# A change to a kernel

A Trainium2 kernel in raw Bass. Each change is traced through the code before it is run; then its result is given, and at the end why.

## The inputs

From the reference program:

~~~python
kernel_name = 'mk_metaformer_d1_conv_nchw128_r2_260359'
_drawn_inputs = setup_inputs
def setup_inputs(seed: int=0):
    np.random.seed(seed)
    _w = jnp.asarray
    def _rec_inputs():
        import jax
        import jax.numpy as jnp
        _gk = jax.random.key(seed)
        x = -0.0001636 + 1 * jax.random.normal(jax.random.fold_in(_gk, 1), (16, 64, 112, 112), jnp.float32)
        return x
    x = _rec_inputs()
    def _L0_conv_setup():
        import jax, jax.numpy as jnp
        import numpy as np
        key = jax.random.key(seed)
        k1, k2, k3 = jax.random.split(key, 3)
        B, C, H, W = (16, 64, 112, 112)
        x = jax.random.normal(k1, (B, C, H, W), dtype=jnp.float32)
        fan_in = 2 * 3 * 3
        bound = 1.0 / np.sqrt(fan_in)
        conv_w = jax.random.uniform(k2, (1, 2, 3, 3), jnp.float32, -bound, bound)
        conv_b = jax.random.uniform(k3, (1,), jnp.float32, -bound, bound)
        return {'x': x, 'conv_w': conv_w, 'conv_b': conv_b}
    _L0_conv_all = _L0_conv_setup()
    _L0_conv_in = {k: v for k, v in _L0_conv_all.items() if k in ('conv_w', 'conv_b')}
    del _L0_conv_all
    def _L0_ffn_setup():
        import jax, jax.numpy as jnp
        import numpy as np
        B, N, D, C, E, K = (8, 4096, 64, 64, 8, 2)
        key = jax.random.key(seed)
        k0, k1, k2 = jax.random.split(key, 3)
        x = jax.random.normal(k0, (B, N, D), dtype=jnp.float32)
        router_w = jax.random.normal(k1, (D, E), dtype=jnp.float32) * 0.05
        router_b = jnp.zeros((E,), dtype=jnp.float32)
        expert_w = jax.random.normal(k2, (E, D, C), dtype=jnp.float32) * (1.0 / np.sqrt(D))
        expert_b = jnp.zeros((E, C), dtype=jnp.float32)
        return {'x': x, 'router_w': router_w, 'router_b': router_b, 'expert_w': expert_w, 'expert_b': expert_b}
    _L0_ffn_all = _L0_ffn_setup()
    _L0_ffn_in = {k: v for k, v in _L0_ffn_all.items() if k in ('router_w', 'router_b', 'expert_w', 'expert_b')}
    del _L0_ffn_all
    return {'x': x, 'L0_conv_conv_w': _L0_conv_in['conv_w'], 'L0_conv_conv_b': _L0_conv_in['conv_b'], 'L0_ffn_router_w': _L0_ffn_in['router_w'], 'L0_ffn_router_b': _L0_ffn_in['router_b'], 'L0_ffn_expert_w': _L0_ffn_in['expert_w'], 'L0_ffn_expert_b': _L0_ffn_in['expert_b']}
def setup_inputs(seed=0):
    import zlib
    import numpy as np
    out = dict(_drawn_inputs(seed))
    spreads = {'L0_ffn_router_b': (0.0, 0.1), 'L0_ffn_expert_b': (0.0, 0.1)}
    factors = {}
    for name, (base, spread) in spreads.items():
        noise = np.random.default_rng([zlib.crc32(name.encode()), seed]).standard_normal(out[name].shape)
        drawn = base * np.exp(spread * noise) if base else spread * noise
        out[name] = jnp.asarray(drawn.astype(out[name].dtype))
    for name, factor in factors.items():
        out[name] = (out[name] * factor).astype(out[name].dtype)
    return out
~~~

## The kernel

This version passes the check below. Parts that the changes do not touch are left out, as marked.

~~~python
from contextlib import ExitStack
import numpy as np
import concourse.bass as bass
from concourse import mybir
F32 = mybir.dt.float32
BF16 = mybir.dt.bfloat16
F16 = mybir.dt.float16
ALU = mybir.AluOpType
ACT = mybir.ActivationFunctionType
AX = mybir.AxisListType
B, CH, H, W = 16, 64, 112, 112
E = 8
P = 128
PAIRS = B // 2
ROWS = 8
STEPS = H // ROWS
TOK = ROWS * W
HALF = TOK // 2
GRP = 2
NGRP = ROWS // GRP
KT = E // 2
UNITS = 2 * KT
LN = 2 * E + 4
T1N = P + LN
XA = 7
EARLY = 6
QN = 2 * E + 2
SR = 3 * 2 * QN
QG, QB, QA, QM = 0, E, 2 * E, 2 * E + 1
EPS1, EPS2 = 1e-6, 1e-5
BIG = 1e30
def constant_arrays():
    f = np.zeros((P, 2 * P + 2 + 3 * W + E), np.float32)
    for b in range(2):
        lo = b * CH
        f[lo:lo + CH, lo:lo + CH] = np.eye(CH) - 1.0 / CH
        f[lo:lo + CH, P + b] = 1.0 / CH
    o = P + 2
    for kw in range(3):
        for w_out in range(W):
            w_in = w_out + kw - 1
            if 0 <= w_in < W:
                f[w_in, o + kw * W + w_out] = 1.0
    o += 3 * W
    f[:, o:o + E] = np.arange(E, 0, -1)
    o += E
    for part in range(3):
        for b in range(2):
            f[part * 2 * QN + b * QN + QM, o + b * CH:o + (b + 1) * CH] = -1.0
    g = np.zeros((P, (UNITS + 1) * P + P), np.float32)
    for part in range(3):
        for b in range(2):
            row = part * 2 * QN + b * QN
            for k in range(KT):
                for e in range(2):
                    lo = (2 * k + b) * P + e * CH
                    g[row + QG + 2 * k + e, lo:lo + CH] = 1.0
            g[row + QA, UNITS * P + b * CH:UNITS * P + (b + 1) * CH] = 1.0
    g[:, (UNITS + 1) * P:] = np.eye(P)
    return f, g
def gated_expert_program(nc, x, conv_w, conv_b, router_w, router_b, expert_w, expert_b, const_f, const_g, out):
    xv = x.rearrange("(q b) c h w -> q (b c) (h w)", b=2)
    ov = out.rearrange("(q b) c h w -> q (b c) (h w)", b=2)
    with ExitStack() as ctx:
        def sb(name, shape, dt=F32):
            return ctx.enter_context(nc.sbuf_tensor(name, shape, dt))
        def ps(name, shape, dt=F32):
            return ctx.enter_context(nc.psum_tensor(name, shape, dt))
        def sem(name):
            return ctx.enter_context(nc.semaphore(name))
        cf = sb("cf", [P, 2 * P + 2 + 3 * W + E])
        cg = sb("cg", [P, (UNITS + 2) * P], BF16)
        gx = sb("gx", [P, UNITS, TOK])
        gx_flat = gx[:, :, :].rearrange("p a t -> p (a t)")
        centre = cf[:, 0:P]
        mean_cols = cf[:, P:P + 2]
        shift = [cf[0:W, P + 2 + kw * W:P + 2 + (kw + 1) * W] for kw in range(3)]
        prio_c = P + 2 + 3 * W
        prio_in = cf[0:W, prio_c:prio_c + E]
        bias_c = prio_c + E
        bias_base = cf[0:SR, bias_c:bias_c + P]
        cg_load = gx_flat[:, 0:(UNITS + 2) * P]
        wst = gx_flat[:, (UNITS + 2) * P:(UNITS + 2) * P + KT * CH]
        ident = cg[0:W, (UNITS + 1) * P:(UNITS + 1) * P + W]
        rhs1 = sb("rhs1", [P, T1N])
        wr = sb("wr", [P, 2 * E])
        wc = sb("wc", [P, KT * CH])
        bh = sb("bh", [SR, P], F16)
        bl = sb("bl", [SR, P], F16)
# ... lines 90 to 95 left out
        xa = sb("xa", [P, XA, TOK])
        xsq = sb("xsq", [W, 2, 2, 2 * ROWS, CH])
        tree = sb("tree", [W, 2 * ROWS * (CH - 2)])
        early_l = sb("early_l", [W, EARLY * ROWS, LN])
        early_s = sb("early_s", [W, 2, EARLY * ROWS * 2])
        logit_mean = sb("logit_mean", [W, H, LN])
        stats = sb("stats", [W, 2, 2 * H])
        pooled = sb("pooled", [W, 2, 2, H + 2])
        std = sb("std", [W, 2 * H])
# ... lines 105 to 133 left out
        ot = sb("ot", [P, 2, TOK])
        gb = ps("gb", [P, 4, 512])
        moe = ps("moe", [P, 2, 512])
        t1 = ps("t1", [P, 512])
        misc = ps("misc", [P, 512])
        misc16 = misc[:, :].bitcast(BF16)
        ld_first = sem("ld_first")
        ld_const = sem("ld_const")
        ld_bias = sem("ld_bias")
        setup_pe = sem("setup_pe")
        setup_dve = sem("setup_dve")
# ... lines 145 to 149 left out
        centred = sem("centred")
        centred_out = sem("centred_out")
# ... lines 152 to 154 left out
        joined = sem("joined")
        b_act = sem("b_act")
        b_dve = sem("b_dve")
# ... lines 158 to 163 left out
        turned = sem("turned")
# ... lines 165 to 168 left out
        a1_out = sem("a1_out")
# ... lines 170 to 172 left out
        FIRST_LOADS, LOADS, BIAS_LOADS = 3 * 16, 5 * 16, 6 * 16
        POOL_SETUP = 1 + 1 + 6 * 5 + 1 + 1 + 2
        def at(r, first, per, n):
            return (r - first) * per + n if isinstance(r, int) else r * per + (n - first * per)
        def due(count):
            return not isinstance(count, int) or count > 0
        def a_at(r, per_step, step, n):
            return at(r, 0, per_step * STEPS, per_step * step + n)
        def b_at(r, per_round, n):
            return at(r, 1, per_round, n)
        def c_at(r, per_step, step, n):
            return at(r, 2, per_step * STEPS, per_step * step + n)
        def slot_at(r, first, step, add):
            return at(r, first, add * STEPS // 2, add * (step // 2 + 1))
        B_DVE, B_POOL, B_ACT, JOINS, LEVELS = 30, 8, 6, 2, 6
        def first_pair(r):
            return isinstance(r, int) and r == 2
        def follows(step, n, Bp, C):
            return C if step + n < STEPS else Bp
        def splits(step, Bp, C):
            if Bp and not C:
                return (STEPS, STEPS + 1) if step == STEPS - 2 else ()
            return (step + 2,) if follows(step, 2, Bp, C) else ()
        def centre_banks(r, C):
            if C:
                return [t1]
            return [t1, moe[:, 0, :], moe[:, 1, :]] + ([misc] if r == 0 else [])
        def centre_bank(r, step, g, C):
            banks = centre_banks(r, C)
            return banks[(NGRP * step + g) % len(banks)]
        def logits_at(step):
            return (early_l, step * ROWS) if step < EARLY else (logit_mean, step * ROWS)
        def stats_at(step):
            n = step % STEPS
            return (early_s if n < EARLY else stats), slice(2 * ROWS * n, 2 * ROWS * (n + 1))
        q_tokens = q[:, :, :].rearrange("w h (b k) -> w (h b) k", b=2)
        by_image = "w (h b) -> w b h"
        def wide(v):
            return v[:, :].unsqueeze(2).to_broadcast([W, 2 * H, E])
        prios = prio[:, :].unsqueeze(1).to_broadcast([W, 2 * H, E])
        def router(eng, r, step, late):
            def own(n):
                if due(count := b_at(r, B_POOL, n)):
                    eng.wait_ge(b_pool, count)
            if (step, late) == (3, True):
                if due(count := b_at(r, B_DVE, 12)):
                    eng.wait_ge(b_dve, count)
                own(0)
                eng.tensor_tensor(lg[:, :, :].rearrange("w (h b) e -> w h b e", b=2),
                                  logit_mean[:, :, 0:2 * E].rearrange("w h (b e) -> w h b e", b=2),
                                  rho[:, :].rearrange("w (h b) -> w h b", b=2).unsqueeze(3)
                                  .to_broadcast([W, H, 2, E]), ALU.mult).then_inc(b_pool, 1)
                own(1)
                eng.tensor_tensor(lg[:, :, :], lg[:, :, :],
# ... lines 227 to 255 left out
        @block.sync
        def _(sp):
            sp.dma_start(cf[:, :], const_f).then_inc(ld_first, 16)
            sp.wait_ge(setup_dve, 1)
            sp.dma_start(wr[0:CH, 0:E], router_w).then_inc(ld_first, 16)
            sp.dma_start(wr[CH:P, E:2 * E], router_w).then_inc(ld_first, 16)
            def load_a(pair, step):
                src = xv[bass.ds(pair, 1), :, step * TOK:(step + 1) * TOK].rearrange("a p t -> p (a t)")
                sp.dma_start(xa[:, step % XA, :], src).then_inc(ld_xa[step % XA], 16)
            def load_c(pairs, step):
                sl = step % 2
                pair = pairs[2] if step < STEPS else pairs[1]
# ... lines 268 to 274 left out
            def store(pairs, step):
                pair = pairs[2] if step >= 0 else pairs[3]
                n = step % STEPS
                dst = ov[bass.ds(pair, 1), :, n * TOK:(n + 1) * TOK].rearrange("a p t -> p (a t)")
                sp.dma_start(dst, ot[:, step % 2, :]).then_inc(stored[step % 2], 16)
            def loads_a(r, pair, steps):
                for step in steps:
                    if due(count := a_at(r, NGRP, step - XA + 1, 0)):
                        sp.wait_ge(centred, count)
                    load_a(pair, step)
            def body(r, A, Bp, C):
                pairs = [r - n if isinstance(r, int) else sp.snap(r - n) for n in range(4)]
                lead = 2 if C else XA - 1
                for step in range(STEPS):
                    if A:
                        first = (2 if isinstance(r, int) and r == 0 else 0) if step == 0 else step + lead
                        loads_a(r, pairs[0], range(first, min(step + lead + 1, STEPS)))
                    stores = C and not (first_pair(r) and step == 0)
                    if stores:
                        if due(count := c_at(r, 2, step - 1, 2)):
                            sp.wait_ge(final, count)
                    if follows(step, 1, Bp, C):
                        load_c(pairs, step + 1)
                    if stores:
                        store(pairs, step - 1)
# ... lines 300 to 325 left out
            for sl in range(2):
                sp.wait_ge(stored[sl], 16 * PAIRS * STEPS // 2)
        @block.tensor
        def _(pe):
            pe.wait_ge(ld_first, FIRST_LOADS)
            pe.matmul(gb[:, 1, 0:2 * E], centre, wr[:, :], start=True, stop=True)
            pe.matmul(gb[:, 2, 0:2], centre, mean_cols, start=True, stop=True).then_inc(setup_pe, 1)
            pe.wait_ge(setup_dve, 2)
            def centre_rows(r, step, g, C):
                if g == 0:
                    if due(count := at(r, 0, STEPS // XA * 16, (step // XA + 1) * 16)):
                        pe.wait_ge(ld_xa[step % XA], count)
                if due(count := a_at(r, NGRP, step, g + 1 - len(centre_banks(r, C)))):
                    pe.wait_ge(centred_out, count)
                bank = centre_bank(r, step, g, C)
                for j in range(GRP):
                    row = g * GRP + j
                    last = pe.matmul(bank[0:W, j * T1N:(j + 1) * T1N], xa[:, step % XA, row * W:(row + 1) * W],
                                     rhs1[:, :], start=True, stop=True)
                last.then_inc(centred, 1)
            def turn(r, step, Bp, C):
                if due(count := c_at(r, 1, step, 1)):
                    pe.wait_ge(part3, count)
                if due(count := c_at(r, 2, step - 1, 2)):
                    pe.wait_ge(a1_out, count)
                if Bp and (step == 3 or not C):
                    if due(count := b_at(r, B_ACT, 2)):
                        pe.wait_ge(b_act, count)
                for j in range(ROWS):
                    last = pe.transpose(misc16[0:SR, j * W:(j + 1) * W],
                                        parts[:, step % 2, j, :, :].rearrange("w a c -> w (a c)"), ident)
                last.then_inc(turned, 1)
            def spread_unit(r, step, u):
                if u >= UNITS:
                    step, u = step + 1, u - UNITS
                if u == 0:
                    if due(count := c_at(r, 1, step, 1)):
                        pe.wait_ge(s_ready, count)
                if due(count := c_at(r, UNITS, step, u - 1)):
                    pe.wait_ge(scaled, count)
                for c in range(2):
                    last = pe.matmul(gb[:, 2 * (u % 2) + c, 0:HALF], cg[0:SR, u * P:(u + 1) * P],
                                     s[:, step % 2, c * HALF:(c + 1) * HALF], start=True, stop=True)
                last.then_inc(spread, 1)
            def spread_a1(r, step, c):
                if c == 0:
                    if due(count := c_at(r, 1, step, 1)):
                        pe.wait_ge(s_ready, count)
                else:
                    if due(count := c_at(r, 2, step, c)):
                        pe.wait_ge(a1_out, count)
                pe.matmul(misc[:, 0:HALF], cg[0:SR, UNITS * P:(UNITS + 1) * P],
                          s[:, step % 2, c * HALF:(c + 1) * HALF], start=True, stop=True).then_inc(a1_spread, 1)
            def biases(r, step, c):
                if due(count := c_at(r, 2, step - 1, c + 1)):
                    pe.wait_ge(final, count)
                for n, w in enumerate((bh, bl)):
                    pe.matmul(moe[:, c, 0:HALF], w[:, :], s[:, step % 2, c * HALF:(c + 1) * HALF],
                              start=(n == 0), stop=False, skip_group_check=True)
            def experts(r, step, k, c):
                if c == 0:
                    if due(count := c_at(r, UNITS, step, 2 * k + 2)):
                        pe.wait_ge(scaled, count)
                for b in range(2):
                    last = pe.matmul(moe[b * CH:(b + 1) * CH, c, 0:HALF], wc[:, k * CH:(k + 1) * CH],
                                     gx[:, 2 * k + b, c * HALF:(c + 1) * HALF],
                                     start=False, stop=(k == KT - 1), skip_group_check=True)
                last.then_inc(mixed, 1)
            def convolve(r, C):
                if due(count := b_at(r, B_DVE, 3)):
                    pe.wait_ge(b_dve, count)
                if C:
                    if due(count := c_at(r, 2, 2, 2)):
                        pe.wait_ge(a1_out, count)
                for n in range(6):
                    ch, kh = n // 3, n % 3
                    last = pe.matmul(misc[0:W, 0:2 * H].rearrange("w (b h) -> w b h", b=2), band[:, n, :],
                                     pooled[:, ch, :, kh:kh + H], start=(n == 0), stop=(n == 5))
                last.then_inc(convolved, 1)
            def body(r, A, Bp, C):
                if first_pair(r):
                    spread_unit(r, 0, 2)
                    spread_unit(r, 0, 3)
                for step in range(STEPS):
                    ahead = follows(step, 1, Bp, C)
                    if ahead:
                        turn(r, step + 1, Bp, C)
                    for k in range(KT):
                        if A and k == 0:
                            centre_rows(r, step, 0, C)
                        if C:
                            if k == 0:
                                biases(r, step, 0)
                            experts(r, step, k, 0)
                        if Bp and not C and step == STEPS - 1 and k < 2:
                            spread_unit(r, STEPS, k)
                        if A and k > 0 and not C:
                            centre_rows(r, step, k, C)
                        if C:
                            if k < KT - 2 or ahead:
                                spread_unit(r, step, 2 * k + 4)
                            if k == 0:
                                biases(r, step, 1)
                            experts(r, step, k, 1)
                        if ahead and k in (1, 2):
                            spread_a1(r, step + 1, k - 1)
                        if Bp and step == 1 and k == KT - 1:
                            convolve(r, C)
                        if C and (k < KT - 2 or ahead):
                            spread_unit(r, step, 2 * k + 5)
                        if A and C and k < KT - 1:
                            centre_rows(r, step, k + 1, C)
            body(0, True, False, False)
            pe.wait_ge(ld_const, LOADS)
            pe.matmul(gb[:, 0, 0:KT * CH], centre, wst, start=True, stop=True).then_inc(setup_pe, 1)
            pe.wait_ge(setup_pool, POOL_SETUP)
            pe.wait_ge(setup_dve, 3)
            body(1, True, True, False)
            body(2, True, True, True)
            with pe.Fori(3, PAIRS) as r:
                body(r, True, True, True)
            body(PAIRS, False, True, True)
            body(PAIRS + 1, False, False, True)
        @block.vector
        def _(dve):
            dve.memset(wr[:, :], 0.0).then_inc(setup_dve, 1)
            dve.memset(eps[:, 0:1], EPS1)
            dve.memset(eps[:, 1:2], EPS2)
            dve.wait_ge(ld_first, FIRST_LOADS)
            dve.tensor_copy(rhs1[:, 0:P], centre)
            dve.tensor_copy(rhs1[:, P + 2 * E:T1N - 2], mean_cols)
            dve.wait_ge(setup_pe, 1)
            dve.tensor_copy(rhs1[:, P:P + 2 * E], gb[:, 1, 0:2 * E])
            dve.tensor_copy(rhs1[:, T1N - 2:T1N], gb[:, 2, 0:2]).then_inc(setup_dve, 1)
            def channel_max(r, step):
                if due(count := a_at(r, NGRP, step, NGRP)):
                    dve.wait_ge(centred_out, count)
                to, cols = stats_at(step)
                dve.tensor_reduce(to[:, 0, cols], xsq[:, step % 2, 0, :, :], AX.X, ALU.max).then_inc(maxed, 1)
            def channel_sums(r, step):
                if due(count := a_at(r, 1, step, 1)):
                    dve.wait_ge(squared, count)
                to, cols = stats_at(step)
                dve.tensor_reduce(to[:, 1, cols], xsq[:, step % 2, 1, :, :], AX.X, ALU.add).then_inc(summed, LEVELS)
# ... lines 470 to 481 left out
            def finish(r, step, c):
                sl = step % 2
                if c == 0:
                    if due(count := c_at(r, 1, step, 1)):
                        dve.wait_ge(scaled_x, count)
                    if due(count := slot_at(r, 2, step - 2, 16)):
                        dve.wait_ge(stored[sl], count)
                if due(count := c_at(r, 2 * KT, step, 2 * KT - 1 + c)):
                    dve.wait_ge(mixed, count)
                cols = slice(c * HALF, (c + 1) * HALF)
                dve.tensor_tensor(ot[:, sl, cols], moe[:, c, 0:HALF], tt[:, sl, cols], ALU.add).then_inc(final, 1)
            def halve_keys(own, n):
                own(n)
                dve.tensor_tensor(half_key[:, :, :], key[:, :, 0:4], key[:, :, 4:8], ALU.max).then_inc(b_dve, 1)
            def largest_key(own, n):
                own(n + 1)
                dve.tensor_tensor(quarter_key[:, :, :], half_key[:, :, 0:2], half_key[:, :, 2:4], ALU.max) \
                   .then_inc(b_dve, 1)
                own(n + 2)
                dve.tensor_tensor(key_max[:, :], quarter_key[:, :, 0], quarter_key[:, :, 1], ALU.max) \
                   .then_inc(b_dve, 1)
            def gate(r, step, place):
                def own(n):
                    if due(count := b_at(r, B_DVE, n)):
                        dve.wait_ge(b_dve, count)
# ... lines 507 to 513 left out
                elif (step, place) == (1, 5):
# ... lines 515 to 517 left out
                    dve.tensor_tensor(pooled[:, 0, :, 1:H + 1], stats[:, 0, :].rearrange(by_image, b=2),
                                      r1[:, :].rearrange(by_image, b=2), ALU.mult).then_inc(b_dve, 1)
                    dve.tensor_tensor(pooled[:, 1, :, 1:H + 1],
                                      logit_mean[:, :, 2 * E + 2:LN].rearrange("w h b -> w b h"),
                                      r1[:, :].rearrange(by_image, b=2), ALU.mult).then_inc(b_dve, 1)
                elif (step, place) == (2, 4):
                    if due(count := b_at(r, B_ACT, 2)):
# ... lines 525 to 528 left out
                elif (step, place) == (2, 6):
                    dve.reciprocal(v2[:, second], sg[:, second]).then_inc(b_dve, 1)
                    own(5)
                    dve.tensor_tensor(av[:, :], v2[:, :], r1[:, :], ALU.mult).then_inc(b_dve, 1)
                elif (step, place) == (2, 7):
                    own(6)
                    dve.tensor_scalar(ap1[:, :], av[:, :], 1.0, None, ALU.add).then_inc(b_dve, 1)
                    dve.tensor_tensor(am[:, :].rearrange("w (h b) -> w h b", b=2),
                                      av[:, :].rearrange("w (h b) -> w h b", b=2),
                                      logit_mean[:, :, 2 * E:2 * E + 2], ALU.mult).then_inc(b_dve, 1)
                elif (step, place) == (3, 0):
                    own(8)
                    dve.tensor_tensor(sg[:, :], ap1[:, :], ap1[:, :], ALU.mult).then_inc(b_dve, 1)
                    own(9)
                    dve.tensor_tensor(v2[:, :], sg[:, :], stats[:, 1, :], ALU.mult).then_inc(b_dve, 1)
                elif (step, place) == (3, 5):
                    if due(count := b_at(r, B_ACT, 3)):
# ... lines 546 to 623 left out
            def reduce_channels(r, step, A, Bp, C):
                if (Bp and step == 0) or (A and step > 0):
                    if step == 1:
                        if due(count := at(r, 0, JOINS, 0)):
                            dve.wait_ge(joined, count)
                    channel_max(r, step - 1)
                    if not C and (step == 0 or not Bp):
                        channel_sums(r, step - 1)
            def body(r, A, Bp, C):
                for step in range(STEPS):
                    if Bp and not C:
                        router(dve, r, step, False)
                    for u in range(UNITS):
                        if C:
                            scale_unit(r, step, u)
                            if u in (1, 2) and not (first_pair(r) and step == 0):
                                finish(r, step - 1, u - 1)
                        if u == 3:
                            reduce_channels(r, step, A, Bp, C)
                        if Bp:
                            gate(r, step, u)
                    if Bp and not C:
                        router(dve, r, step, True)
# ... lines 647 to 657 left out
                finish(PAIRS + 1, STEPS - 1, c)
        @block.scalar
        def _(act):
            act.wait_ge(setup_dve, 2)
            def centred_to_sbuf(r, step, g, C):
                sl = step % 2
                if g == 0:
                    if due(count := a_at(r, LEVELS, step - 1, 0)):
                        act.wait_ge(summed, count)
                    if due(count := a_at(r, 1, step - 1, 0)):
                        act.wait_ge(maxed, count)
                if due(count := a_at(r, NGRP, step, g + 1)):
                    act.wait_ge(centred, count)
                src = centre_bank(r, step, g, C)[0:W, 0:GRP * T1N].rearrange("w (j n) -> w j n", j=GRP)
                act.activation(xsq[:, sl, 0, 2 * GRP * g:2 * GRP * (g + 1), :]
                               .rearrange("w (j b) c -> w j (b c)", b=2), src[:, :, 0:P], ACT.Copy)
                if step >= EARLY and g == 0:
                    if due(count := b_at(r, B_POOL, 1)):
                        act.wait_ge(b_pool, count)
                to, row = logits_at(step)
                row += g * GRP
                act.activation(to[:, row:row + GRP, :], src[:, :, P:T1N], ACT.Copy).then_inc(centred_out, 1)
            def square(r, step):
                if due(count := a_at(r, NGRP, step, NGRP)):
                    act.wait_ge(centred_out, count)
                act.activation(xsq[:, step % 2, 1, :, :], xsq[:, step % 2, 0, :, :], ACT.Square) \
                   .then_inc(squared, 1)
            def part_one(r, step):
                n = step % STEPS
                if due(count := c_at(r, 1, step - 2, 1)):
                    act.wait_ge(turned, count)
                if step >= STEPS:
                    if due(count := b_at(r, B_POOL, B_POOL)):
                        act.wait_ge(b_pool, count)
                    if due(count := b_at(r, B_DVE, B_DVE)):
                        act.wait_ge(b_dve, count)
                act.activation(parts[:, step % 2, :, 0, :], q[:, n * ROWS:(n + 1) * ROWS, :], ACT.Copy) \
                   .then_inc(part1, 1)
            def part_two(r, step):
                if due(count := c_at(r, 1, step, 1)):
                    act.wait_ge(rest1, count)
                act.activation(parts[:, step % 2, :, 1, :], res[:, step % 2, :, :], ACT.Copy).then_inc(part2, 1)
            def turned_to_sbuf(r, step):
                if due(count := c_at(r, 1, step, 1)):
                    act.wait_ge(turned, count)
                if due(count := c_at(r, 2 * KT, step - 2, 2 * KT)):
                    act.wait_ge(mixed, count)
                act.activation(s[:, step % 2, :], misc16[0:SR, 0:TOK], ACT.Copy).then_inc(s_ready, 1)
            def a1_to_sbuf(r, step, c):
                if due(count := c_at(r, 2, step, c + 1)):
                    act.wait_ge(a1_spread, count)
                if c == 0:
                    if due(count := c_at(r, 1, step - 2, 1)):
                        act.wait_ge(scaled_x, count)
                act.activation(a1s[:, step % 2, c * HALF:(c + 1) * HALF], misc[:, 0:HALF], ACT.Copy) \
                   .then_inc(a1_out, 1)
            def join_early(r):
# ... lines 715 to 720 left out
                if due(count := a_at(r, NGRP, EARLY, 0)):
                    act.wait_ge(centred_out, count)
                act.activation(stats[:, :, 0:EARLY * ROWS * 2], early_s[:, :, :], ACT.Copy).then_inc(joined, 1)
                act.activation(logit_mean[:, 0:EARLY * ROWS, :], early_l[:, :, :], ACT.Copy).then_inc(joined, 1)
            def gate(r, step):
                if step == 0:
                    if due(count := a_at(r, LEVELS, 0, 0)):
                        act.wait_ge(summed, count)
                    if due(count := at(r, 0, JOINS, 0)):
                        act.wait_ge(joined, count)
                    act.activation(std[:, :], stats[:, 1, :], ACT.Sqrt, bias=eps[:, 0:1], scale=1.0 / CH) \
                       .then_inc(b_act, 1)
                elif step == 1:
                    if due(count := b_at(r, 1, 1)):
                        act.wait_ge(convolved, count)
                    act.activation(ex[:, :].rearrange(by_image, b=2),
                                   misc[0:W, 0:2 * H].rearrange("w (b h) -> w b h", b=2),
                                   ACT.Exp, bias=ncb[:, :], scale=-1.0).then_inc(b_act, 1)
                elif step == 3:
                    if due(count := b_at(r, B_DVE, 10)):
                        act.wait_ge(b_dve, count)
                    act.activation(std[:, :], v2[:, :], ACT.Sqrt, bias=eps[:, 1:2], scale=1.0 / CH) \
                       .then_inc(b_act, 1)
                elif step == 6:
                    if due(count := b_at(r, B_DVE, 17)):
                        act.wait_ge(b_dve, count)
                    act.activation(ge[:, :, :], wide(key_max), ACT.Copy).then_inc(b_act, 1)
                elif step == 8:
                    if due(count := b_at(r, B_DVE, 20)):
                        act.wait_ge(b_dve, count)
                    act.activation(ex[:, :], top[:, :], ACT.Exp).then_inc(b_act, 1)
                elif step == 10:
                    if due(count := b_at(r, B_DVE, 27)):
                        act.wait_ge(b_dve, count)
                    act.activation(ge[:, :, :], wide(key_max), ACT.Copy).then_inc(b_act, 1)
            def body(r, A, Bp, C):
                for step in range(STEPS):
                    if follows(step, 1, Bp, C):
                        turned_to_sbuf(r, step + 1)
                    if A and step == 0:
                        if due(count := at(r, 0, JOINS, 0)):
                            act.wait_ge(joined, count)
                    if A:
                        centred_to_sbuf(r, step, 0, C)
                    for n in splits(step, Bp, C):
                        part_one(r, n)
                    if Bp and step in (3, 6, 8, 10):
                        gate(r, step)
                    for g in range(1, NGRP):
                        if A:
                            centred_to_sbuf(r, step, g, C)
                        if g < 3 and follows(step, 1, Bp, C):
                            a1_to_sbuf(r, step + 1, g - 1)
                        if g == 1:
                            for n in splits(step, Bp, C):
                                part_two(r, n)
                        if Bp and (step, g) == (0, 2):
                            gate(r, step)
                    if Bp and step == 1:
                        gate(r, step)
                    if A:
                        square(r, step)
                        if step == 11:
                            join_early(r)
# ... lines 785 to 795 left out
            def link(ins):
                done[0] += 1
                ins.then_inc(setup_pool, 1)
                pool.wait_ge(setup_pool, done[0])
# ... lines 800 to 831 left out
            def rest_one(r, step):
                n = step % STEPS
                if due(count := c_at(r, 1, step, 1)):
                    pool.wait_ge(part1, count)
                if due(count := c_at(r, 1, step - 2, 1)):
                    pool.wait_ge(part3, count)
                pool.tensor_tensor(res[:, step % 2, :, :], q[:, n * ROWS:(n + 1) * ROWS, :],
                                   parts[:, step % 2, :, 0, :], ALU.subtract).then_inc(rest1, 1)
            def part_three(r, step):
                if due(count := c_at(r, 1, step, 1)):
                    pool.wait_ge(part2, count)
                pool.tensor_tensor(parts[:, step % 2, :, 2, :], res[:, step % 2, :, :],
                                   parts[:, step % 2, :, 1, :], ALU.subtract).then_inc(part3, 1)
# ... lines 845 to 853 left out
            def body(r, A, Bp, C):
                for step in range(STEPS):
                    for n in splits(step, Bp, C):
                        rest_one(r, n)
                    if not C:
                        for n in splits(step, Bp, C):
                            part_three(r, n)
                    if Bp and C:
                        router(pool, r, step, False)
                    if (Bp and C and step == 0) or (A and Bp and step > 0):
                        if step == 1:
                            if due(count := at(r, 0, JOINS, 0)):
                                pool.wait_ge(joined, count)
                        channel_sums(r, step - 1)
                    if C:
                        for n in splits(step, Bp, C):
                            part_three(r, n)
                    if follows(step, 1, Bp, C):
                        scale_x(r, step + 1)
                    if Bp and C:
                        router(pool, r, step, True)
# ... lines 875 to 881 left out
_INS = ['x', 'L0_conv_conv_w', 'L0_conv_conv_b', 'L0_ffn_router_w', 'L0_ffn_router_b', 'L0_ffn_expert_w',
        'L0_ffn_expert_b']
_OUT = ((B, CH, H, W), 'float32')
def kernel(**inputs):
# ... lines 886 to 891 left out
    for name, a in named:
        arrays[f"in_{name}_dram"] = a
        args.append(nc.dram_tensor(f"in_{name}_dram", a.shape, mybir.dt.from_np(a.dtype), kind="ExternalInput").ap())
    args.append(nc.dram_tensor("out_0_dram", _OUT[0], mybir.dt.from_np(np.dtype(_OUT[1])), kind="ExternalOutput").ap())
# ... lines 896 to 899 left out
~~~

## The check

Each version is built for the chip and then run in the instruction-level simulator with its race detector on. The run must end, and the outputs must be finite and agree with the reference within bounds. A version can fail by a data race, a semaphore race, a deadlock, NaN or inf, wrong values, a read of memory that it has not written, or a refusal by the build. The simulator fills memory that was never written with NaN and refuses most reads of bytes that still belong to an earlier tile.

## Change 1, to the kernel above

~~~diff
--- before.py
+++ after.py
@@ -16,12 +16,13 @@
 STEPS = H // ROWS
 TOK = ROWS * W
 HALF = TOK // 2
-GRP = 2
+GRP = 4
 NGRP = ROWS // GRP
 KT = E // 2
 UNITS = 2 * KT
-LN = 2 * E + 4
-T1N = P + LN
+LN = E + 2
+T1N = CH + LN
+CC = P + CH + 1
 XA = 7
 EARLY = 6
 QN = 2 * E + 2
@@ -30,12 +31,13 @@
 EPS1, EPS2 = 1e-6, 1e-5
 BIG = 1e30
 def constant_arrays():
-    f = np.zeros((P, 2 * P + 2 + 3 * W + E), np.float32)
+    f = np.zeros((P, CC + 3 * W + E + P), np.float32)
     for b in range(2):
         lo = b * CH
         f[lo:lo + CH, lo:lo + CH] = np.eye(CH) - 1.0 / CH
-        f[lo:lo + CH, P + b] = 1.0 / CH
-    o = P + 2
+        f[lo:lo + CH, P:P + CH] = np.eye(CH) - 1.0 / CH
+    f[:, P + CH] = 1.0 / CH
+    o = CC
     for kw in range(3):
         for w_out in range(W):
             w_in = w_out + kw - 1
@@ -68,14 +70,15 @@
             return ctx.enter_context(nc.psum_tensor(name, shape, dt))
         def sem(name):
             return ctx.enter_context(nc.semaphore(name))
-        cf = sb("cf", [P, 2 * P + 2 + 3 * W + E])
+        cf = sb("cf", [P, CC + 3 * W + E + P])
         cg = sb("cg", [P, (UNITS + 2) * P], BF16)
         gx = sb("gx", [P, UNITS, TOK])
         gx_flat = gx[:, :, :].rearrange("p a t -> p (a t)")
         centre = cf[:, 0:P]
-        mean_cols = cf[:, P:P + 2]
-        shift = [cf[0:W, P + 2 + kw * W:P + 2 + (kw + 1) * W] for kw in range(3)]
-        prio_c = P + 2 + 3 * W
+        centre_one = cf[:, P:P + CH]
+        mean_col = cf[:, P + CH:CC]
+        shift = [cf[0:W, CC + kw * W:CC + (kw + 1) * W] for kw in range(3)]
+        prio_c = CC + 3 * W
         prio_in = cf[0:W, prio_c:prio_c + E]
         bias_c = prio_c + E
         bias_base = cf[0:SR, bias_c:bias_c + P]
@@ -83,7 +86,7 @@
         wst = gx_flat[:, (UNITS + 2) * P:(UNITS + 2) * P + KT * CH]
         ident = cg[0:W, (UNITS + 1) * P:(UNITS + 1) * P + W]
         rhs1 = sb("rhs1", [P, T1N])
-        wr = sb("wr", [P, 2 * E])
+        wr = sb("wr", [P, E])
         wc = sb("wc", [P, KT * CH])
         bh = sb("bh", [SR, P], F16)
         bl = sb("bl", [SR, P], F16)
@@ -96,9 +99,9 @@
         xa = sb("xa", [P, XA, TOK])
         xsq = sb("xsq", [W, 2, 2, 2 * ROWS, CH])
         tree = sb("tree", [W, 2 * ROWS * (CH - 2)])
-        early_l = sb("early_l", [W, EARLY * ROWS, LN])
+        early_l = sb("early_l", [W, EARLY * ROWS, 2, LN])
         early_s = sb("early_s", [W, 2, EARLY * ROWS * 2])
-        logit_mean = sb("logit_mean", [W, H, LN])
+        logit_mean = sb("logit_mean", [W, H, 2, LN])
         stats = sb("stats", [W, 2, 2 * H])
         pooled = sb("pooled", [W, 2, 2, H + 2])
         std = sb("std", [W, 2 * H])
@@ -134,9 +137,9 @@
         ot = sb("ot", [P, 2, TOK])
         gb = ps("gb", [P, 4, 512])
         moe = ps("moe", [P, 2, 512])
-        t1 = ps("t1", [P, 512])
-        misc = ps("misc", [P, 512])
-        misc16 = misc[:, :].bitcast(BF16)
+        tm = ps("tm", [P, 2, 512])
+        misc = tm[:, 1, :]
+        misc16 = misc.bitcast(BF16)
         ld_first = sem("ld_first")
         ld_const = sem("ld_const")
         ld_bias = sem("ld_bias")
@@ -193,13 +196,11 @@
             if Bp and not C:
                 return (STEPS, STEPS + 1) if step == STEPS - 2 else ()
             return (step + 2,) if follows(step, 2, Bp, C) else ()
-        def centre_banks(r, C):
-            if C:
-                return [t1]
-            return [t1, moe[:, 0, :], moe[:, 1, :]] + ([misc] if r == 0 else [])
-        def centre_bank(r, step, g, C):
-            banks = centre_banks(r, C)
-            return banks[(NGRP * step + g) % len(banks)]
+        def centre_pairs(C):
+            return [tm] if C else [moe, gb[:, 2:4, :]]
+        def centre_pair(step, g, C):
+            pairs = centre_pairs(C)
+            return pairs[(NGRP * step + g) % len(pairs)]
         def logits_at(step):
             return (early_l, step * ROWS) if step < EARLY else (logit_mean, step * ROWS)
         def stats_at(step):
@@ -219,7 +220,7 @@
                     eng.wait_ge(b_dve, count)
                 own(0)
                 eng.tensor_tensor(lg[:, :, :].rearrange("w (h b) e -> w h b e", b=2),
-                                  logit_mean[:, :, 0:2 * E].rearrange("w h (b e) -> w h b e", b=2),
+                                  logit_mean[:, :, :, 0:E],
                                   rho[:, :].rearrange("w (h b) -> w h b", b=2).unsqueeze(3)
                                   .to_broadcast([W, H, 2, E]), ALU.mult).then_inc(b_pool, 1)
                 own(1)
@@ -256,9 +257,8 @@
         @block.sync
         def _(sp):
             sp.dma_start(cf[:, :], const_f).then_inc(ld_first, 16)
-            sp.wait_ge(setup_dve, 1)
-            sp.dma_start(wr[0:CH, 0:E], router_w).then_inc(ld_first, 16)
-            sp.dma_start(wr[CH:P, E:2 * E], router_w).then_inc(ld_first, 16)
+            sp.dma_start(wr[0:CH, :], router_w).then_inc(ld_first, 16)
+            sp.dma_start(wr[CH:P, :], router_w).then_inc(ld_first, 16)
             def load_a(pair, step):
                 src = xv[bass.ds(pair, 1), :, step * TOK:(step + 1) * TOK].rearrange("a p t -> p (a t)")
                 sp.dma_start(xa[:, step % XA, :], src).then_inc(ld_xa[step % XA], 16)
@@ -328,22 +328,31 @@
         @block.tensor
         def _(pe):
             pe.wait_ge(ld_first, FIRST_LOADS)
-            pe.matmul(gb[:, 1, 0:2 * E], centre, wr[:, :], start=True, stop=True)
-            pe.matmul(gb[:, 2, 0:2], centre, mean_cols, start=True, stop=True).then_inc(setup_pe, 1)
-            pe.wait_ge(setup_dve, 2)
+            pe.matmul(gb[:, 1, 0:E], centre, wr[:, :], start=True, stop=True)
+            pe.matmul(gb[:, 2, 0:1], centre, mean_col, start=True, stop=True).then_inc(setup_pe, 1)
+            pe.wait_ge(setup_dve, 1)
             def centre_rows(r, step, g, C):
                 if g == 0:
                     if due(count := at(r, 0, STEPS // XA * 16, (step // XA + 1) * 16)):
                         pe.wait_ge(ld_xa[step % XA], count)
-                if due(count := a_at(r, NGRP, step, g + 1 - len(centre_banks(r, C)))):
+                if due(count := a_at(r, NGRP, step, g + 1 - len(centre_pairs(C)))):
                     pe.wait_ge(centred_out, count)
-                bank = centre_bank(r, step, g, C)
+                if C and g == 0:
+                    if due(count := c_at(r, 2, step + 1, 2)):
+                        pe.wait_ge(a1_out, count)
+                pair = centre_pair(step, g, C)
                 for j in range(GRP):
                     row = g * GRP + j
-                    last = pe.matmul(bank[0:W, j * T1N:(j + 1) * T1N], xa[:, step % XA, row * W:(row + 1) * W],
-                                     rhs1[:, :], start=True, stop=True)
+                    for b in range(2):
+                        chans = slice(b * CH, (b + 1) * CH)
+                        last = pe.matmul(pair[0:W, b, j * T1N:(j + 1) * T1N],
+                                         xa[chans, step % XA, row * W:(row + 1) * W], rhs1[chans, :],
+                                         start=True, stop=True)
                 last.then_inc(centred, 1)
-            def turn(r, step, Bp, C):
+            def turn(r, step, A, Bp, C):
+                if A and C:
+                    if due(count := a_at(r, NGRP, step - 1, 0)):
+                        pe.wait_ge(centred_out, count)
                 if due(count := c_at(r, 1, step, 1)):
                     pe.wait_ge(part3, count)
                 if due(count := c_at(r, 2, step - 1, 2)):
@@ -363,6 +372,9 @@
                         pe.wait_ge(s_ready, count)
                 if due(count := c_at(r, UNITS, step, u - 1)):
                     pe.wait_ge(scaled, count)
+                if first_pair(r + 1) and step == STEPS:
+                    if due(count := a_at(r, NGRP, STEPS, 0)):
+                        pe.wait_ge(centred_out, count)
                 for c in range(2):
                     last = pe.matmul(gb[:, 2 * (u % 2) + c, 0:HALF], cg[0:SR, u * P:(u + 1) * P],
                                      s[:, step % 2, c * HALF:(c + 1) * HALF], start=True, stop=True)
@@ -391,12 +403,15 @@
                                      gx[:, 2 * k + b, c * HALF:(c + 1) * HALF],
                                      start=False, stop=(k == KT - 1), skip_group_check=True)
                 last.then_inc(mixed, 1)
-            def convolve(r, C):
+            def convolve(r, A, C):
                 if due(count := b_at(r, B_DVE, 3)):
                     pe.wait_ge(b_dve, count)
                 if C:
                     if due(count := c_at(r, 2, 2, 2)):
                         pe.wait_ge(a1_out, count)
+                if A and C:
+                    if due(count := a_at(r, NGRP, 2, 0)):
+                        pe.wait_ge(centred_out, count)
                 for n in range(6):
                     ch, kh = n // 3, n % 3
                     last = pe.matmul(misc[0:W, 0:2 * H].rearrange("w (b h) -> w b h", b=2), band[:, n, :],
@@ -409,37 +424,35 @@
                 for step in range(STEPS):
                     ahead = follows(step, 1, Bp, C)
                     if ahead:
-                        turn(r, step + 1, Bp, C)
+                        turn(r, step + 1, A, Bp, C)
                     for k in range(KT):
-                        if A and k == 0:
-                            centre_rows(r, step, 0, C)
+                        if A and not C and k % 2 == 0:
+                            centre_rows(r, step, k // 2, C)
                         if C:
                             if k == 0:
                                 biases(r, step, 0)
                             experts(r, step, k, 0)
-                        if Bp and not C and step == STEPS - 1 and k < 2:
-                            spread_unit(r, STEPS, k)
-                        if A and k > 0 and not C:
-                            centre_rows(r, step, k, C)
+                        if Bp and not C and step == STEPS - 1 and k >= 2:
+                            spread_unit(r, STEPS, k - 2)
                         if C:
                             if k < KT - 2 or ahead:
                                 spread_unit(r, step, 2 * k + 4)
                             if k == 0:
                                 biases(r, step, 1)
                             experts(r, step, k, 1)
-                        if ahead and k in (1, 2):
-                            spread_a1(r, step + 1, k - 1)
-                        if Bp and step == 1 and k == KT - 1:
-                            convolve(r, C)
+                        if ahead and k < 2:
+                            spread_a1(r, step + 1, k)
                         if C and (k < KT - 2 or ahead):
                             spread_unit(r, step, 2 * k + 5)
-                        if A and C and k < KT - 1:
-                            centre_rows(r, step, k + 1, C)
+                        if A and C and k >= 2:
+                            centre_rows(r, step, k - 2, C)
+                    if Bp and step == 1:
+                        convolve(r, A, C)
             body(0, True, False, False)
             pe.wait_ge(ld_const, LOADS)
             pe.matmul(gb[:, 0, 0:KT * CH], centre, wst, start=True, stop=True).then_inc(setup_pe, 1)
             pe.wait_ge(setup_pool, POOL_SETUP)
-            pe.wait_ge(setup_dve, 3)
+            pe.wait_ge(setup_dve, 2)
             body(1, True, True, False)
             body(2, True, True, True)
             with pe.Fori(3, PAIRS) as r:
@@ -448,15 +461,14 @@
             body(PAIRS + 1, False, False, True)
         @block.vector
         def _(dve):
-            dve.memset(wr[:, :], 0.0).then_inc(setup_dve, 1)
             dve.memset(eps[:, 0:1], EPS1)
             dve.memset(eps[:, 1:2], EPS2)
             dve.wait_ge(ld_first, FIRST_LOADS)
-            dve.tensor_copy(rhs1[:, 0:P], centre)
-            dve.tensor_copy(rhs1[:, P + 2 * E:T1N - 2], mean_cols)
+            dve.tensor_copy(rhs1[:, 0:CH], centre_one)
+            dve.tensor_copy(rhs1[:, CH + E:T1N - 1], mean_col)
             dve.wait_ge(setup_pe, 1)
-            dve.tensor_copy(rhs1[:, P:P + 2 * E], gb[:, 1, 0:2 * E])
-            dve.tensor_copy(rhs1[:, T1N - 2:T1N], gb[:, 2, 0:2]).then_inc(setup_dve, 1)
+            dve.tensor_copy(rhs1[:, CH:CH + E], gb[:, 1, 0:E])
+            dve.tensor_copy(rhs1[:, T1N - 1:T1N], gb[:, 2, 0:1]).then_inc(setup_dve, 1)
             def channel_max(r, step):
                 if due(count := a_at(r, NGRP, step, NGRP)):
                     dve.wait_ge(centred_out, count)
@@ -518,7 +530,7 @@
                     dve.tensor_tensor(pooled[:, 0, :, 1:H + 1], stats[:, 0, :].rearrange(by_image, b=2),
                                       r1[:, :].rearrange(by_image, b=2), ALU.mult).then_inc(b_dve, 1)
                     dve.tensor_tensor(pooled[:, 1, :, 1:H + 1],
-                                      logit_mean[:, :, 2 * E + 2:LN].rearrange("w h b -> w b h"),
+                                      logit_mean[:, :, :, E + 1].rearrange("w h b -> w b h"),
                                       r1[:, :].rearrange(by_image, b=2), ALU.mult).then_inc(b_dve, 1)
                 elif (step, place) == (2, 4):
                     if due(count := b_at(r, B_ACT, 2)):
@@ -535,7 +547,7 @@
                     dve.tensor_scalar(ap1[:, :], av[:, :], 1.0, None, ALU.add).then_inc(b_dve, 1)
                     dve.tensor_tensor(am[:, :].rearrange("w (h b) -> w h b", b=2),
                                       av[:, :].rearrange("w (h b) -> w h b", b=2),
-                                      logit_mean[:, :, 2 * E:2 * E + 2], ALU.mult).then_inc(b_dve, 1)
+                                      logit_mean[:, :, :, E], ALU.mult).then_inc(b_dve, 1)
                 elif (step, place) == (3, 0):
                     own(8)
                     dve.tensor_tensor(sg[:, :], ap1[:, :], ap1[:, :], ALU.mult).then_inc(b_dve, 1)
@@ -658,7 +670,7 @@
                 finish(PAIRS + 1, STEPS - 1, c)
         @block.scalar
         def _(act):
-            act.wait_ge(setup_dve, 2)
+            act.wait_ge(setup_dve, 1)
             def centred_to_sbuf(r, step, g, C):
                 sl = step % 2
                 if g == 0:
@@ -668,15 +680,16 @@
                         act.wait_ge(maxed, count)
                 if due(count := a_at(r, NGRP, step, g + 1)):
                     act.wait_ge(centred, count)
-                src = centre_bank(r, step, g, C)[0:W, 0:GRP * T1N].rearrange("w (j n) -> w j n", j=GRP)
+                src = centre_pair(step, g, C)[0:W, :, 0:GRP * T1N].rearrange("w b (j n) -> w b j n", j=GRP)
                 act.activation(xsq[:, sl, 0, 2 * GRP * g:2 * GRP * (g + 1), :]
-                               .rearrange("w (j b) c -> w j (b c)", b=2), src[:, :, 0:P], ACT.Copy)
+                               .rearrange("w (j b) c -> w b j c", b=2), src[:, :, :, 0:CH], ACT.Copy)
                 if step >= EARLY and g == 0:
                     if due(count := b_at(r, B_POOL, 1)):
                         act.wait_ge(b_pool, count)
                 to, row = logits_at(step)
                 row += g * GRP
-                act.activation(to[:, row:row + GRP, :], src[:, :, P:T1N], ACT.Copy).then_inc(centred_out, 1)
+                act.activation(to[:, row:row + GRP, :, :].rearrange("w j b n -> w b j n"), src[:, :, :, CH:T1N],
+                               ACT.Copy).then_inc(centred_out, 1)
             def square(r, step):
                 if due(count := a_at(r, NGRP, step, NGRP)):
                     act.wait_ge(centred_out, count)
@@ -721,7 +734,7 @@
                 if due(count := a_at(r, NGRP, EARLY, 0)):
                     act.wait_ge(centred_out, count)
                 act.activation(stats[:, :, 0:EARLY * ROWS * 2], early_s[:, :, :], ACT.Copy).then_inc(joined, 1)
-                act.activation(logit_mean[:, 0:EARLY * ROWS, :], early_l[:, :, :], ACT.Copy).then_inc(joined, 1)
+                act.activation(logit_mean[:, 0:EARLY * ROWS, :, :], early_l[:, :, :, :], ACT.Copy).then_inc(joined, 1)
             def gate(r, step):
                 if step == 0:
                     if due(count := a_at(r, LEVELS, 0, 0)):
@@ -755,27 +768,28 @@
                     act.activation(ge[:, :, :], wide(key_max), ACT.Copy).then_inc(b_act, 1)
             def body(r, A, Bp, C):
                 for step in range(STEPS):
-                    if follows(step, 1, Bp, C):
+                    ahead = follows(step, 1, Bp, C)
+                    if ahead:
                         turned_to_sbuf(r, step + 1)
+                    for n in splits(step, Bp, C):
+                        part_one(r, n)
+                    if Bp and step in (3, 6, 8, 10):
+                        gate(r, step)
+                    if ahead:
+                        a1_to_sbuf(r, step + 1, 0)
+                    for n in splits(step, Bp, C):
+                        part_two(r, n)
+                    if ahead:
+                        a1_to_sbuf(r, step + 1, 1)
                     if A and step == 0:
                         if due(count := at(r, 0, JOINS, 0)):
                             act.wait_ge(joined, count)
                     if A:
                         centred_to_sbuf(r, step, 0, C)
-                    for n in splits(step, Bp, C):
-                        part_one(r, n)
-                    if Bp and step in (3, 6, 8, 10):
+                    if Bp and step == 0:
                         gate(r, step)
-                    for g in range(1, NGRP):
-                        if A:
-                            centred_to_sbuf(r, step, g, C)
-                        if g < 3 and follows(step, 1, Bp, C):
-                            a1_to_sbuf(r, step + 1, g - 1)
-                        if g == 1:
-                            for n in splits(step, Bp, C):
-                                part_two(r, n)
-                        if Bp and (step, g) == (0, 2):
-                            gate(r, step)
+                    if A:
+                        centred_to_sbuf(r, step, 1, C)
                     if Bp and step == 1:
                         gate(r, step)
                     if A:
~~~

### Trace

1. Hunks in order.
 - Constants: GRP 4, NGRP 2, LN 10, T1N 74, CC 193. `const_f` gains `centre_one` and a single mean column.
 - Buffers: `cf` is re-laid out, `wr` becomes [P, 8], `early_l` and `logit_mean` become [W, ., 2, 10].
 - PSUM: `t1` and `misc` become `tm` [P, 2, 512], with `misc = tm[:, 1, :]`.
 - Banks: `centre_pairs` gives `[tm]` under C, else `[moe, gb[:, 2:4, :]]`.
 - sync: the wait on `setup_dve` is removed.
 - tensor: two K=64 matmuls per row; new waits in `centre_rows`, `turn`, `spread_unit`, `convolve`; order moved within `body`.
 - vector: the `wr` memset is removed, `rhs1` is filled differently, slices of `logit_mean` change.
 - scalar: four-dimensional evacuations; `body` reordered so that a1 and the splits precede centring.

2. Constants. `cf` width is 193 + 336 + 8 + 128. The bias block starts at `prio_c + E` = 537, and the builder reaches the same `o` by `o += 3 * W` and `o += E`. The `rhs1` columns are 0:64 centre, 64:72 router, 72 mean, 73 centred mean, all written before the `setup_dve` increment. `wr` is filled over both halves by two DMAs counted in FIRST_LOADS = 48, so the memset is not missed. Contracting over 64 rows makes one mean column serve either image.

3. Setup counts. The vector engine's first increment is now on the last `rhs1` copy; tensor and scalar wait for 1, and tensor later for 2 where it waited for 3. The third old increment is in left-out lines, as is any further waiter. The printed counts all move down by one.

4. PSUM size and matmul legality. gb 4 + moe 2 + tm 2 = 8 banks. GRP * T1N = 296 fp32, inside the 512 of a bank. The matmuls for b = 0 and b = 1 start at partitions 0 and 64, so they are different row tiles. The Trainium skill's PSUM page warns that two row tiles must not write one bank at once; here b selects the bank (`pair[0:W, b, ...]`), so they write different banks.

5. Rounds without C. Unit n = 2·step + g uses pair g. The wait is `a_at(r, 2, step, g - 1)`: for n = 2 it is centred_out >= 1, for n = 27 it is 26, so unit n-2 has left. In round 0, `gb` bank 2 was read by the vector engine before `setup_dve` 1.

6. Round 1 into round 2: can `biases(2, 0, 0)` write `moe`, or a spread write gb 2:4, before round 1 is evacuated? At step 13, k = 2, `centre_rows(13, 1)` comes first, then `spread_unit(1, 14, 0)` waits centred_out >= `a_at(1, 2, 14, 0)` = 56. That is every unit of rounds 0 and 1, and it stands ahead of all later PE work. The scalar side gets there: its a1 copies for step 14 need the spreads at k = 0 and 1, both earlier on PE.

7. Evacuation. src is [112, 2, 4, 74] and the xsq view is "w b j c" over 8 of 16 rows per group; g = 0 covers 0:8 and g = 1 covers 8:16. Logits go to `to[:, row:row+4]` with matching order. `logit_mean[..., 0:E]`, `[..., E]` and `[..., E + 1]` pick logits, mean and centred mean as the old columns did.

8. Order under C, a middle trip (r = 4, step 5). PE: turn(6), biases, experts, `spread_a1(6, 0)` at k = 0, `spread_a1(6, 1)` at k = 1, `centre_rows(5, 0)` at k = 2, `centre_rows(5, 1)` at k = 3. ACT: turned_to_sbuf(6), part_one(7), a1(6, 0), part_two(7), a1(6, 1), centred(5, 0), centred(5, 1). The wait a1_out `c_at(r, 2, 6, 2)` in `centre_rows` is met before ACT needs `centred`. At k = 3, `spread_unit` 11 needs unit (6, 1) scaled, which precedes `channel_max(5)` at u = 3 of the next trip. No cycle shows in printed lines; the gate's first place and several later ones are left out.

9. Bank 1 of `tm` under A and C. Its users are turn, spread_a1, convolve and both centre groups.
 - turn to spread_a1(0): closed by s_ready.
 - spread_a1(0) to (1): closed by a1_out.
 - spread_a1(1) to centre g0: closed by the new a1_out wait.
 - g0 to g1: closed by centred_out 2·step + 1.
 - g1 to the next turn: the new lines `if A and C:` / `a_at(r, NGRP, step - 1, 0)`.
 - convolve: waits centred_out `a_at(r, 2, 2, 0)`, then turn(3) waits b_act 2.

10. Does that g1-to-turn wait exist at every boundary? From Fori round 7 to `body(PAIRS, False, True, True)`, the first PE work is `turn(8, 1, A=False, Bp, C)`. Immediately before it on PE stands `centre_rows(7, 13, 1)`, which fills both banks of `tm` and increments centred to 224. With A false, the block `if A and C:` is skipped, so centred_out >= 224 is not awaited.

11. The remaining waits of turn(8, 1).
 - part3 >= `c_at(8, 1, 1, 1)` = 6·14 + 2 = 86. The pool gives that value in round 7, step 13, by part_three(15). It waits part2, which ACT's part_two(15) increments before centred(7, 13, 0). Ahead of it, the pool's `channel_sums(7, 12)` concerns step 12, not 13; its unseen interior is not relied on.
 - a1_out >= `c_at(8, 2, 0, 2)` = 170. ACT reaches this by a1_to_sbuf(14, 1) in round 7, step 13, again ahead of centred(7, 13, 0). PE already waited for that value in `centre_rows(7, 13, 0)`.
 - b_act: skipped, since step is 1 and C is true.

 None of these follows centred(7, 13, 1). Earlier on PE, `centre_rows(7, 13, 1)` waited centred_out for g0 only, that is 223.

12. Consequence. Transposes write `misc16[0:108, 0:896]`, which is 448 fp32 words of bank 1, all quadrants. ACT, released by centred = 224, reads `tm[0:112, :, 0:296]` in two activations at the same time. The bytes overlap and nothing orders the two, and it is also a same-bank access by two engines. The old code kept centring in `t1` there, so no such wait was needed then. Within round 8 the later turns follow ACT's subsequent work, so only this boundary is open.

13. Weighing. Layout, setup, round 1 to 2 and the steady loop close by the cited lines. The missing order at the entry to body(8) holds on every schedule, since no semaphore chain links the read to the transposes. Corrupted logits for image 1 of the last pair would be a later effect; the race detector meets the access first. The forecast is a data race on bank 1 of `tm` at the entry to the draining round.

Verdict before the run: it fails with a data race (chance of passing: 5 in 100).

### Result

The version failed with a data race.

~~~text
PsumBankConflict: PSUM bank conflict (core 0): Activation READ(tm) and the earlier PE WRITE(tm) both use PSUM bank 7, partitions 0-31, and nothing orders them: the earlier instruction is PE instruction #5727 and engine Activation is only synchronized with PE instructions through #5719.
Prior Instruction I-4221 :  PE Matmult out=[dt.bfloat16@tm_set+1808:[[2048, 108], [1, 112]]] in=[dt.bfloat16@cg_set+1152:[[1280, 112], [1, 112]], dt.bfloat16@parts_set+1620:[[1728, 112], [1, 108]]] start_tensor_calc=True stop_tensor_calc=True is_transpose=True tile_size=(128, 128) tile_position=(0, 0)  update:S[turned]++1
Current Instruction I-9881 : ACT Activation wait:S[centred]>=R[Activation_tmp_9878] out=[dt.float32@xsq_set+2560:[[4096, 112], [64, 2], [128, 4], [1, 64]]] in=[dt.float32@tm_set:[[1024, 112], [512, 2], [74, 4], [1, 64]], 0, 1, 0] func=ActivationFunctionType.Copy 
~~~

## Trying a fix

Step 10 found it: I-4221, the eighth transpose (offset 1808, PE #5727), belongs to `turn(8, 1)`; I-9881, `xsq` offset 2560, is odd-step group 1, the copy of (7, 13). Bank 7 is `tm` bank 1. The repair must await centred_out 224 there only, since 226 never comes.

~~~diff
--- before.py
+++ after.py
@@ -351,5 +351,5 @@
                 last.then_inc(centred, 1)
             def turn(r, step, A, Bp, C):
-                if A and C:
+                if C and (A or (Bp and step == 1)):
                     if due(count := a_at(r, NGRP, step - 1, 0)):
                         pe.wait_ge(centred_out, count)
~~~

At entry to `body(PAIRS, False, True, True)` the wait becomes centred_out >= 8 * 28 + 0 = 224, reached by the copy of (7, 13, 1), which needs nothing from `turn(8, 1)`. Later turns of that round and round 9 gain no wait, so no unreachable count arises. Rounds with A are unchanged. The reported access comes late in the run, so a hidden fault could remain mainly in rounds 8 and 9 or in the values. Chance of passing: 87 in 100.

The patched version passed the check.

The run confirms that the awaited 224 is reachable and that the check finds no second fault behind the first in rounds 8 and 9; it covers the simulator only. The patch cures the fault. It gives up the overlap of round 8's first transposes with the last centring copy, which shared a bank, and keeps the whole change.

## Why change 1 failed

The deciding rule is the one on the Trainium skill's PSUM page: two engines may not touch one bank and quadrant unordered. Before the change, centring under C used `t1`, a bank apart from `misc`, so `turn` needed no wait on `centred_out`. By that page a chip raises `PSUM_COLLISION` when the two accesses overlap in time, and colliding reads mostly return wrong data; the transposes can also overwrite values that ACT has not read.

The trace in hindsight. The forecast of a data race was right. Step 10 decided it by asking whether the new wait in `turn` survives at the entry to the body with A false, and step 11 closed the escape routes; both hold. The pass of the patched version settles for the simulator the doubts of steps 3 and 8, whose remaining increments, gate places and waiters are in left-out lines. The patch adds a wait at no other boundary, which supports the words "only this boundary is open" in step 12.

To carry over. When a change moves a buffer into a PSUM bank that another user already shares, check each guarding wait at the first trip after the producer's phase ends, since a guard keyed to the current phase flag can be skipped there while the last read is still pending.
